# A change to a kernel

A Trainium2 kernel in Tile. Each change is traced through the code before it is run; then its result is given, and at the end why.

## The inputs

The reference program's inputs, by name, type and shape:

~~~text
L0_attn_x: float32 [8, 1024, 256]
L0_attn_W_kv_down: float32 [256, 128]
L0_attn_W_k_up: float32 [128, 256]
L0_attn_W_v_up: float32 [128, 256]
L0_attn_W_q: float32 [256, 256]
L0_attn_W_q_rope: float32 [256, 32]
L0_attn_W_k_rope: float32 [128, 32]
L0_attn_W_o: float32 [256, 256]
L0_ffn_wqkv: float32 [2, 256, 1536]
L0_ffn_q_scale: float32 [2, 64]
L0_ffn_k_scale: float32 [2, 64]
L0_ffn_wo: float32 [2, 512, 256]
L0_ffn_ln_g: float32 [2, 256]
L0_ffn_ln_b: float32 [2, 256]
L0_ffn_w1: float32 [2, 256, 1364]
L0_ffn_b1: float32 [2, 1364]
L0_ffn_w2: float32 [2, 682, 256]
L0_ffn_b2: float32 [2, 256]
~~~

## The kernel

This version passes the check below. Parts that the changes do not touch are left out, as marked.

~~~python
import itertools
import math
from contextlib import ExitStack
import numpy as np
import concourse.bass as bass
import concourse.tile as tile
from concourse import mybir
from concourse._compat import with_exitstack
from concourse.masks import make_identity
F32 = mybir.dt.float32
AF = mybir.ActivationFunctionType
ALU = mybir.AluOpType
AX = mybir.AxisListType
PSUM = bass.MemoryType.PSUM
P = 128
D = 256
T = 1024
NT = T // P
EPS = 1e-5
MASKED = 1e30
TOP = 3e38
NH, HD, DR = 16, 16, 32
NPAIR = NH // 2
KD = HD + DR
VW = HD + 1
SCALE = 1.0 / math.sqrt(HD + DR)
QS = -SCALE
LOW, HIGH = 1e-30, 1e10
TURN = 1e17
DEPTH, HEADS, DH, WINDOW = 2, 8, 64, 128
INNER = HEADS * DH
HID = int(D * 4 * 2 / 3)
HCH = [(i, min(P, HID - i)) for i in range(0, HID, P)]
NHC = len(HCH)
CH = 512
NCH = T // CH
class Evacuate:
    def __init__(self, nc, pattern):
        self.nc, self.pattern, self.n = nc, pattern, 0
    def __call__(self, out, in_):
        to = self.pattern[self.n % len(self.pattern)]
        self.n += 1
        if to == "v":
            self.nc.vector.tensor_copy(out, in_)
        else:
            self.nc.scalar.copy(out, in_)
# ... lines 47 to 74 left out
):
    nc = tc.nc
    B = x.shape[0]
    const = ctx.enter_context(tc.tile_pool(name="const", bufs=1))
    dram = ctx.enter_context(tc.tile_pool(name="dram", bufs=1, space=bass.MemoryType.DRAM))
    ident = const.tile([P, P], F32, name="ident")
    make_identity(nc, ident)
    half = const.tile([P, 16], F32, name="half")
    nc.gpsimd.memset(half, -0.5)
    x2d = [dram.tile([P, NT, D], F32, tag=f"x2d{b}", name=f"x2d{b}") for b in range(B)]
    def rsqrt(out_, in_, n):
        nc.gpsimd.tensor_tensor(out_, in_, half[:, :n], ALU.pow)
    def norm_transposed(xt, dst, off, wide, tag, small, psum, evac, b):
        norm_some(xt, NT, dst, off, wide, tag, small, psum, evac, b)
    def norm_some(xt, n, dst, off, wide, tag, small, psum, evac, b):
        mv = small.tile([P, n, 2], F32, tag="mv", name=f"mv{b}")
        for t in range(n):
            st = small.tile([P, 6], F32, tag="bnst", name=f"bnst{b}_{t}")
            nc.vector.bn_stats(st, xt[:, t, :])
            nc.vector.bn_aggr(mv[:, t, :], st)
        ve = small.tile([P, n], F32, tag="ve", name=f"ve{b}")
        nc.vector.tensor_scalar(ve, mv[:, :, 1], EPS, None, ALU.add)
        rstd = small.tile([P, n], F32, tag="rstd", name=f"rstd{b}")
        rsqrt(rstd, ve, n)
        for g in range(n // 4):
            xn = wide.tile([P, 4, D], F32, tag=tag, name=f"xn{b}_{g}")
# ... lines 101 to 105 left out
            for c in range(2):
                ps = psum.tile([P, 512], F32, tag="mm", name=f"psn{b}_{g}_{c}")
# ... lines 108 to 110 left out
    def mla(ctx: ExitStack, verdict):
        wp = ctx.enter_context(tc.tile_pool(name="w_mla", bufs=1))
        p1 = ctx.enter_context(tc.tile_pool(name="p1", bufs=1))
        even = ctx.enter_context(tc.tile_pool(name="even", bufs=1))
        xp = ctx.enter_context(tc.tile_pool(name="x_mla", bufs=3))
        odd = ctx.enter_context(tc.tile_pool(name="odd", bufs=1))
        late = ctx.enter_context(tc.tile_pool(name="late", bufs=1))
        small = ctx.enter_context(tc.tile_pool(name="small1", bufs=2))
        pscore = ctx.enter_context(tc.tile_pool(name="pscore", bufs=2, space=PSUM))
        pacc = ctx.enter_context(tc.tile_pool(name="pacc", bufs=1, space=PSUM))
        psum = ctx.enter_context(tc.tile_pool(name="psum1", bufs=2, space=PSUM))
        of = (even, odd)
        on_v, on_a = Evacuate(nc, "v"), Evacuate(nc, "a")
        HALF = [slice(n * 512, (n + 1) * 512) for n in range(2)]
        def load_x(b):
            xt = xp.tile([P, NT, D], F32, tag="x", name=f"x{b}")
            for g in range(2):
                nc.sync.dma_start(
                    xt[:, 4 * g : 4 * g + 4, :],
                    x[b, g * 512 : (g + 1) * 512].rearrange("(t p) d -> p t d", p=P),
                )
            return xt
        def times(out, w, rhs, start, stop):
            nc.tensor.matmul(out, w, rhs, start=start, stop=stop)
        def flip(out, t):
            nc.tensor.transpose(out, t, ident)
        first = load_x(0)
        wkvd = wp.tile([P, 2, P], F32, name="wkvd")
        nc.scalar.dma_start(wkvd, W_kv_down.rearrange("(c p) d -> p c d", p=P))
        wqrope = wp.tile([P, 2, DR], F32, name="wqrope")
        wkrope = wp.tile([P, DR], F32, name="wkrope")
        nc.scalar.dma_start(wqrope, W_q_rope.rearrange("(c p) d -> p c d", p=P))
        nc.scalar.dma_start(wkrope, W_k_rope)
        tab = wp.tile([P, 2, T], F32, name="tab")
        nc.scalar.dma_start(tab, rope_tab)
        wqnat = wp.tile([P, 2, D], F32, name="wqnat")
        nc.sync.dma_start(wqnat, W_q.rearrange("(c p) d -> p c d", p=P))
        wknat = wp.tile([P, D], F32, name="wknat")
        nc.sync.dma_start(wknat, W_k_up)
        wv = wp.tile([P, D], F32, name="wv")
        nc.sync.dma_start(wv, W_v_up)
        wout = late.tile([P, 2, D], F32, name="wout")
        nc.sync.dma_start(wout, W_o.rearrange("(c p) d -> p c d", p=P))
        wqr = wp.tile([P, 2, P], F32, name="wqr")
        wkr = wp.tile([P, 1, P], F32, name="wkr")
        HR = DR // 2
# ... lines 157 to 161 left out
        wq = wp.tile([P, 2, 2, 4, 2, HD], F32, name="wq")
        wk = wp.tile([P, 2, 4, 2, HD], F32, name="wk")
        mask = wp.tile([P, 2], F32, name="mask")
# ... lines 165 to 178 left out
        for i in range(2):
            t = of[i].tile([P, NT, NH * VW + 32 - VW], F32, name=f"v{i}")
# ... lines 181 to 183 left out
        ers = [late.tile([P, 1280 + 2048 * c], F32, name=f"er{c}") for c in range(2)]
        most = wp.tile([P, B * 12], F32, name="most")
        least = wp.tile([P, B * 12], F32, name="least")
        class Batch:
            def __init__(self, b):
                self.b = b
                self.sums = {}
            def load(self):
                self.x = load_x(self.b) if self.b else first
            def statistics(self, n, part):
                b = self.b
                if part == 0:
                    if n == 0:
                        self.found = []
                    self.mv = small.tile([P, 4, 2], F32, tag="mv", name=f"mv{b}_{n}")
                mv = self.mv
                st = small.tile([P, 2, 6], F32, tag="bnst", name=f"bnst{b}_{n}_{part}")
# ... lines 201 to 206 left out
                ve = small.tile([P, 4], F32, tag="ve", name=f"ve{b}_{n}")
                nc.vector.tensor_scalar(ve, mv[:, :, 1], EPS, None, ALU.add)
                rstd = small.tile([P, 4], F32, tag="rstd", name=f"rstd{b}_{n}")
                rsqrt(rstd, ve, 4)
                self.found.append((mv, rstd))
            def normalise(self, n, part):
                mv, rstd = self.found[n]
                if part == 0:
                    if n == 0:
                        self.xn = []
                    self.xn.append(p1.tile([P, 4, D], F32, tag="xn", name=f"xn{self.b}_{n}", bufs=3))
                xn = self.xn[n]
                for i in (2 * part, 2 * part + 1):
                    nc.vector.tensor_scalar(
                        xn[:, i, :], self.x[:, 4 * n + i, :], mv[:, i, 0:1], rstd[:, i : i + 1],
                        ALU.subtract, ALU.mult,
                    )
            def turn(self, n):
                if n == 0:
                    self.xnT = p1.tile([P, 2, T], F32, tag="xnT", name=f"xnT{self.b}")
                for c in range(2):
                    ps = psum.tile([P, 512], F32, tag="mm", name=f"psn{self.b}_{n}_{c}")
                    for i in range(4):
                        flip(ps[:, i * P : (i + 1) * P], self.xn[n][:, i, c * P : (c + 1) * P])
                    on_a(self.xnT[:, c, HALF[n]], ps)
            def dense(self, name, ws, rhs, n, c):
                if c == 0:
                    self.sums[name, n] = psum.tile([P, 512], F32, tag="mm", name=f"{name}{self.b}_{n}")
                ps = self.sums[name, n]
                times(ps, ws[c], rhs[c][:, HALF[n]], c == 0, c == len(ws) - 1)
                return self.sums.pop((name, n)) if c == len(ws) - 1 else None
            def down(self, n, c):
                if n == c == 0:
                    self.xnc = [self.xnT[:, 0, :], self.xnT[:, 1, :]]
                    self.ckvT = p1.tile([P, T], F32, tag="ckvT", name=f"ckvT{self.b}")
                ps = self.dense("psc", [wkvd[:, 0, :], wkvd[:, 1, :]], self.xnc, n, c)
                if ps is not None:
                    on_a(self.ckvT[:, HALF[n]], ps)
            def rope_q(self, n, c):
                if n == c == 0:
                    self.rq = p1.tile([P, T], F32, tag="rq", name=f"rq{self.b}")
                ps = self.dense("psrq", [wqr[:, 0, :], wqr[:, 1, :]], self.xnc, n, c)
                if ps is not None:
                    nc.vector.tensor_tensor(self.rq[:, HALF[n]], ps, tab[:, 0, HALF[n]], ALU.mult)
            def rope_k(self, n):
                if n == 0:
                    self.rk = p1.tile([P, T], F32, tag="rk", name=f"rk{self.b}")
                ps = self.dense("psrk", [wkr[:, 0, :]], [self.ckvT], n, 0)
                nc.vector.tensor_tensor(self.rk[:, HALF[n]], ps, tab[:, 1, HALF[n]], ALU.mult)
            def query(self, m, n, c):
                if m == 0 and n == 1 and c == 0:
                    self.q = of[self.b % 2].tile([P, 2, T], F32, tag="q", name=f"q{self.b}")
                ps = self.dense(f"psq{m}_", [wq[:, 0, m, :], wq[:, 1, m, :]], self.xnc, n, c)
                if ps is not None:
                    on_a(self.q[:, m, HALF[n]], ps)
            def keys(self, m, n):
                if n == 0:
                    if m == 0:
                        self.k = []
                    for e in range(2):
                        g = 2 * m + e
                        self.k.append(of[self.b % 2].tile([P, T], F32, tag=f"k{g}", name=f"k{self.b}_{g}"))
                ps = self.dense(f"psk{m}_", [wk[:, m, :]], [self.ckvT], n, 0)
                for e in range(2):
                    nc.scalar.activation(
                        self.k[2 * m + e][:, HALF[n]], ps, AF.Identity, scale=mask[:, e : e + 1]
                    )
            def value(self, g):
                self.v = vs[self.b % 2]
                ps = psum.tile([P, 512], F32, tag="mm", name=f"psv{self.b}_{g}")
                for i in range(2):
                    t = 2 * g + i
                    times(ps[:, i * D : (i + 1) * D], self.ckvT[:, t * P : (t + 1) * P], wv, True, True)
                on_v(
                    self.v[:, 2 * g : 2 * g + 2, : NH * VW].rearrange("p a (h d) -> p a h d", h=NH)[..., :HD],
                    ps.rearrange("p (a h d) -> p a h d", a=2, h=NH),
                )
            def block(self, c, kb):
                q0 = max(c * 512, kb * P)
                w = (c + 1) * 512 - q0
                at = 0
                for i in list(range(4 * c + 1)) + [4 * c + 1, 4 * c + 3, 4 * c + 2]:
                    if i == kb:
                        break
                    at += (c + 1) * 512 - max(c * 512, i * P)
                return q0, w, ers[c][:, at : at + w]
            def rotary(self, c, kb):
                q0, w, er = self.block(c, kb)
                ps = psum.tile([P, 512], F32, tag="mm", name=f"psR{self.b}_{c}_{kb}")
                times(ps[:, :w], self.rk[:, kb * P : (kb + 1) * P], self.rq[:, q0 : q0 + w], True, True)
                n = 12 * self.b + 8 * (1 - c) + kb
                nc.scalar.activation(er, ps[:, :w], AF.Exp, scale=SCALE, accum_out=most[:, n : n + 1])
                nc.vector.tensor_reduce(least[:, n : n + 1], er, AX.X, ALU.min)
                if q0 == kb * P:
                    nc.gpsimd.affine_select(
                        out=er[:, :P], in_=er[:, :P], pattern=[[1, P]],
                        compare_op=ALU.is_ge, fill=0.0, base=0, channel_multiplier=-1,
                    )
            def start(self):
                b = self.b
                self.onat = late.tile([P, NT, NH, HD], F32, tag="onat", name=f"onat{b}")
                self.rs = small.tile([P, NT, NH], F32, tag="rs", name=f"rs{b}")
                self.acc = {}
            def scores(self, key, parts):
                two = [pscore.tile([P, 2, 512], F32, tag="sc", name=f"sc{self.b}_{key}_{i}") for i in range(2)]
# ... lines 312 to 322 left out
                for i, sc in enumerate(two):
                    pt = late.tile([P, 2, 512], F32, tag="pt", name=f"pt{self.b}_{key}_{i}", bufs=6)
                    nc.scalar.activation(pt, sc, AF.Exp, scale=SCALE)
                    pts.append(pt)
                return pts
            def turned(self, parts, pts):
                c, g, kb = parts[0]
                _, w, er = self.block(c, kb)
                if len(parts) == 2 and parts[1][1] == g:
                    er = ers[c][:, sum(512 for i in range(4 * c + 1)) :][:, :512]
                    w = 512
                er = er.unsqueeze(1)
                for pt in pts:
                    t = pt.rearrange("p j (s w) -> p (j s) w", w=w)
                    nc.vector.tensor_tensor(t, t, er.to_broadcast([P, 1024 // w, w]), ALU.mult)
            def values(self, parts, pts):
                lo, ended = 0, []
                for c, g, kb in parts:
                    q0, w, _ = self.block(c, kb)
                    if kb == 0:
                        self.acc[g] = pacc.tile([P, 512], F32, tag=f"acc{g % 2}", name=f"acc{self.b}_{c}_{g}")
# ... lines 344 to 351 left out
                    if kb == 4 * c + 3:
                        oT = late.tile([P, 512], F32, tag="oaT", name=f"oaT{self.b}_{c}_{g}", bufs=2)
# ... lines 354 to 356 left out
            def finished(self, c, g, oT):
                ps = psum.tile([P, 4, 4, 32], F32, tag="mm", name=f"pst{self.b}_{c}_{g}")
                for i in range(4):
                    flip(ps[:, i].rearrange("p h d -> p (h d)"), oT[:, i * P : (i + 1) * P])
                r = self.rs[:, 4 * c : 4 * c + 4, 4 * g : 4 * g + 4]
                nc.vector.reciprocal(r, ps[:, :, :, HD])
                nc.vector.tensor_tensor(
                    self.onat[:, 4 * c : 4 * c + 4, 4 * g : 4 * g + 4, :], ps[:, :, :, :HD],
                    r.unsqueeze(3).to_broadcast([P, 4, 4, HD]), ALU.mult,
                )
            def out_turn(self, t):
                if t == 4:
                    self.oTs, self.adds = {}, {}
                elif t == 0:
                    verdict(self.rs.rearrange("p t h -> p (t h)"), f"a{self.b}")
                ps = psum.tile([P, 4, P], F32, tag="mm", name=f"pso{self.b}_{t}")
                for i in range(4):
                    flat = self.onat[:, t + i // 2].rearrange("p h d -> p (h d)")
                    flip(ps[:, i, :], flat[:, (i % 2) * P : (i % 2 + 1) * P])
                self.oTs[t] = late.tile([P, 4, P], F32, tag="oT", name=f"oT{self.b}_{t}", bufs=2)
                on_a(self.oTs[t], ps)
            def out_add(self, t, i):
                if i == 0:
                    self.adds[t] = psum.tile([P, 2, D], F32, tag="mm", name=f"psx{self.b}_{t}")
                ps = self.adds[t]
                for c in range(2):
                    times(ps[:, i], self.oTs[t][:, 2 * i + c, :], wout[:, c, :], c == 0, c == 1)
                if i == 1:
                    del self.oTs[t], self.adds[t]
                    two = slice(t, t + 2)
                    nc.vector.tensor_tensor(self.x[:, two, :], ps, self.x[:, two, :], ALU.add)
                    nc.sync.dma_start(x2d[self.b][:, two], self.x[:, two, :])
        beside = {}
        def at(step, who, name, *args):
            beside.setdefault(step, []).append((who, name, args))
# ... lines 392 to 431 left out
        def do(b, step, only=(-1, 0, 1)):
            for who, name, args in beside.get(step, []):
                if who in only and 0 <= b + who < B:
                    getattr(batches[b + who], name)(*args)
# ... lines 436 to 444 left out
        E = mybir.EngineType
# ... lines 446 to 465 left out
        ok = small.tile([P, 2, B * 12], F32, tag="okr", name="okr", bufs=1)
        nc.vector.tensor_scalar(ok[:, 0, :], most, TURN, None, ALU.is_le)
        nc.vector.tensor_scalar(ok[:, 1, :], least, 1 / TURN, None, ALU.is_ge)
        verdict.add(ok.rearrange("p m n -> p (m n)"), "turn")
    ST = CH // P
    NF = HID // P
    FULL = NF * P
    REST = HID - FULL
    def local(ctx: ExitStack, verdict):
        wa = ctx.enter_context(tc.tile_pool(name="w_att", bufs=1))
        small = ctx.enter_context(tc.tile_pool(name="small3", bufs=4))
        px = ctx.enter_context(tc.tile_pool(name="l_x", bufs=3))
        pxT = ctx.enter_context(tc.tile_pool(name="l_xT", bufs=2))
        p1 = ctx.enter_context(tc.tile_pool(name="l1", bufs=1))
        p2 = ctx.enter_context(tc.tile_pool(name="l2", bufs=2))
        ppair = [ctx.enter_context(tc.tile_pool(name="pair0", bufs=1, space=PSUM))]
        psum = ctx.enter_context(tc.tile_pool(name="psum3", bufs=2, space=PSUM))
        ppair.append(ctx.enter_context(tc.tile_pool(name="pair1", bufs=1, space=PSUM)))
        pacc = ctx.enter_context(tc.tile_pool(name="pacc3", bufs=1, space=PSUM))
        evac = Evacuate(nc, "a")
        ones = p1.tile([P, 32], F32, name="ones_l")
        nc.gpsimd.memset(ones, 1.0)
        rest_hid = p1.tile([P, CH], F32, name="rest_hid")
        nc.gpsimd.memset(rest_hid, 0.0)
        nc.gpsimd.memset(rest_hid[32:64], 1.0)
        stats = p1.tile([P, 2, B * DEPTH * NT], F32, name="stats")
        xs = [dram.tile([P, NT, D], F32, tag=f"xs{b}", name=f"xs{b}") for b in range(B)]
        ys = [dram.tile([T + 1, D], F32, tag=f"y{i}", name=f"y{i}") for i in range(3)]
        zero = p1.tile([1, P], F32, name="zero")
        nc.gpsimd.memset(zero, 0.0)
        for y in ys:
            nc.sync.dma_start(y[0:1, P:], zero)
        H = DH // 2
        def load_attention(l):
            w = {}
            w["qkv"] = wa.tile([P, 2, 3 * INNER], F32, tag="qkv", name=f"l_qkv{l}")
            nc.sync.dma_start(w["qkv"], wqkv[l].rearrange("(c p) e -> p c e", p=P))
            for name, src in (("cos", xpos_cos), ("sin", xpos_sin)):
                w[name] = wa.tile([P, NT, 2, DH], F32, tag=name, name=f"l_{name}{l}")
                nc.scalar.dma_start(w[name], src)
                f = wa.tile([P, 2, DH], F32, tag=f"f{name}", name=f"l_f{name}{l}")
                for i, sc_ in enumerate((q_scale, k_scale)):
                    if name == "cos":
                        nc.scalar.dma_start(f[:, i, :], sc_[l].partition_broadcast(P))
                    else:
                        nc.scalar.dma_start(f[:, i, :H], sc_[l, H:].partition_broadcast(P))
                        nc.scalar.dma_start(f[:, i, H:], sc_[l, :H].partition_broadcast(P))
                nc.vector.tensor_tensor(
                    w[name], w[name], f.unsqueeze(1).to_broadcast([P, NT, 2, DH]), ALU.mult
                )
            return w
        def load_o(l):
            w = wa.tile([P, 4, D], F32, tag="o", name=f"l_o{l}")
            for g in range(2):
                for j in range(4):
                    h = 4 * g + j
                    nc.sync.dma_start(
                        w[32 * j : 32 * j + 32, 2 * g : 2 * g + 2],
                        wo[l, h * DH : (h + 1) * DH].rearrange("(a p) e -> p a e", a=2),
                    )
            return w
        def load_mlp(l):
            w = {}
            w["1"] = wa.tile([P, 2, 2 * NF + 1, P], F32, tag="1", name=f"l_1{l}")
            w["b1"] = wa.tile([P, 2 * NF + 1], F32, tag="b1", name=f"l_b1{l}")
            w["2"] = wa.tile([P, NF + 1, D], F32, tag="2", name=f"l_2{l}")
            w["gain"] = wa.tile([P, 2], F32, tag="gain", name=f"l_g{l}")
            w["shift"] = wa.tile([P, 2], F32, tag="shift", name=f"l_s{l}")
# ... lines 534 to 563 left out
        def load_x2(b, n):
            xt = p1.tile([P, ST, D], F32, tag="x2", name=f"x2_{b}_{n}")
            nc.sync.dma_start(xt, x2d[b][:, ST * n : ST * n + ST])
            return xt
        def statistics(t, key):
            mv = small.tile([P, ST, 2], F32, tag="mv", name=f"mv{key}")
            for i in range(ST):
                st = small.tile([P, 6], F32, tag="bnst", name=f"bnst{key}_{i}")
                nc.vector.bn_stats(st, t[:, i, :])
                nc.vector.bn_aggr(mv[:, i, :], st)
            ve = small.tile([P, ST], F32, tag="ve", name=f"ve{key}")
            nc.vector.tensor_scalar(ve, mv[:, :, 1], EPS, None, ALU.add)
            rstd = small.tile([P, ST], F32, tag="rstd", name=f"rstd{key}")
            rsqrt(rstd, ve, ST)
            return mv, rstd
        def normalise(t, found):
            mv, rstd = found
            for i in range(ST):
                nc.vector.tensor_scalar(
                    t[:, i, :], t[:, i, :], mv[:, i, 0:1], rstd[:, i : i + 1], ALU.subtract, ALU.mult
                )
        def turn(dst, off, t, key, w=None):
            for c in range(2):
                ps = psum.tile([P, CH], F32, tag="mm", name=f"pst{key}_{c}")
                for i in range(ST):
                    nc.tensor.transpose(ps[:, i * P : (i + 1) * P], t[:, i, c * P : (c + 1) * P], ident)
                if w is None:
                    evac(dst[:, c, off : off + CH], ps)
                else:
                    nc.scalar.activation(
                        dst[:, c, off : off + CH], ps, AF.Identity, scale=w["gain"][:, c : c + 1],
                        bias=w["shift"][:, c : c + 1],
                    )
        def stream(b, l):
            xs_ = px.tile([P, NT, D], F32, tag="xs", name=f"xs{b}_{l}")
# ... lines 599 to 609 left out
            xT = pxT.tile([P, 2, T + 1], F32, tag="xT", name=f"xT{b}_{l}")
# ... lines 611 to 614 left out
        qT = p1.tile([P, 4, T], F32, name="qT")
        pairs = [pool.tile([P, 4, 2 * P], F32, name=f"pair{i}") for i, pool in enumerate(ppair)]
# ... lines 617 to 619 left out
        class Pass:
            def __init__(self, n, l, b, w, x_, xT):
                self.n, self.l, self.b, self.w, self.x_, self.xT = n, l, b, w, x_, xT
                self.y = ys[n % 3]
                self.hs, self.rot, self.vs, self.kTs, self.pts, self.oTs = {}, {}, {}, {}, {}, {}
            def key(self, i):
                return f"{self.b}_{self.l}_{i}"
            def left(self, i):
                return (self.xT[:, 0, 1 + i * P : 1 + (i + 1) * P], self.xT[:, 1, i * P : (i + 1) * P])
            def qk(self, i):
                key, w = self.key(i), self.w
                A, S = w["cos"], w["sin"]
# ... lines 632 to 638 left out
                sq = p1.tile([P, 2, HEADS, DH], F32, tag="sq", name=f"sq{key}")
                nc.scalar.activation(sq, qk, AF.Square)
                t1 = p1.tile([P, 2, HEADS, DH], F32, tag="t1", name=f"t1{key}", bufs=3)
                nc.vector.tensor_tensor(t1, qk, A[:, i].unsqueeze(2).to_broadcast([P, 2, HEADS, DH]), ALU.mult)
                t2 = p1.tile([P, 2, HEADS, DH], F32, tag="t2", name=f"t2{key}")
# ... lines 644 to 648 left out
                ss = small.tile([P, 2, HEADS], F32, tag="ss", name=f"ss{key}")
                nc.vector.tensor_reduce(ss, sq, AX.X, ALU.add)
                nc.vector.tensor_scalar(ss, ss, 1e-24, None, ALU.max)
                rn = small.tile([P, 2, HEADS], F32, tag="rn", name=f"rn{key}")
# ... lines 653 to 656 left out
            def v(self, i):
                key = self.key(i)
                pv = psum.tile([P, INNER], F32, tag="mm", name=f"pv{key}")
                for c in range(2):
                    nc.tensor.matmul(
                        pv, self.left(i)[c], self.w["qkv"][:, c, 2 * INNER :], start=(c == 0), stop=(c == 1)
                    )
                self.vs[i] = p1.tile([P, INNER], F32, tag="v", name=f"v{key}", bufs=6)
                evac(self.vs[i], pv)
            def transposes(self, i, n):
# ... lines 667 to 669 left out
                else:
                    dst = self.kTs[i] = p1.tile([P, 4, P], F32, tag="kT", name=f"kT{key}", bufs=2)
                ps = psum.tile([P, 4, P], F32, tag="mm", name=f"psq{key}_{n}")
# ... lines 673 to 678 left out
            def scores(self, i, g):
# ... lines 680 to 695 left out
                pt = p1.tile([P, 4, 2 * P], F32, tag="pt", name=f"pt{key}", bufs=5)
                nc.scalar.activation(pt[:, :, : n * P], flat[:, :, : n * P], AF.Exp, scale=-1.0)
                nc.gpsimd.affine_select(
                    out=pt[:, :, :P], in_=pt[:, :, :P], pattern=[[0, 4], [1, P]],
# ... lines 700 to 707 left out
            def values(self, i, turn):
                vs, pts = self.vs, self.pts
                if turn == 0:
                    self.o = pacc.tile([P, 2, 4, P], F32, tag="acc", name=f"o{self.key(i)}")
# ... lines 712 to 733 left out
            def divide(self, i):
                key, oTs, o = self.key(i), self.oTs, self.o
                s = o[:, :, 2, :]
                rs = p2.tile([P, 2, P], F32, tag="lrs", name=f"rs{key}")
                nc.vector.reciprocal(rs, s)
                if i % 2 == 0:
                    oTs[i // 2] = p2.tile([P, 4, 2 * P], F32, tag="oT", name=f"oT{key}")
# ... lines 741 to 747 left out
            def output(self, n):
# ... lines 749 to 751 left out
                ps = psum.tile([P, 2, D], F32, tag="mm", name=f"psw{key}_{n}")
# ... lines 753 to 764 left out
                if o == 0:
                    self.hs[m - 1] = p2.tile([P, ST, D], F32, tag="h", name=f"h{key}_{m - 1}")
# ... lines 767 to 772 left out
        def look_at_chunk(k):
            if k < len(chunks):
                n, m = chunks[k]
                found[k] = statistics(made[n].hs[m], f"h{made[n].key(m)}")
        def norm_chunk(k):
            if k < len(chunks):
                n, m = chunks[k]
                normalise(made[n].hs[m], found.pop(k))
        def turn_chunk(k, w):
            if k < len(chunks):
                n, m = chunks[k]
                ds[k] = p2.tile([P, 2, CH], F32, tag="d", name=f"d{made[n].key(m)}")
                turn(ds[k], 0, made[n].hs.pop(m), f"h{made[n].key(m)}", w)
        def mlp():
# ... lines 787 to 793 left out
            for k, (q, n) in enumerate(chunks):
# ... lines 795 to 797 left out
                def up(i):
                    ps = psum.tile([P, CH], F32, tag="mm", name=f"ag{key}_{i}")
                    for c in range(2):
                        nc.tensor.matmul(ps, w["1"][:, c, i, :], d[:, c, :], start=(c == 0), stop=(c == 1))
                    return ps
                hid = p1.tile([P, NF, CH], F32, tag="hid", name=f"hid{key}")
                for i in range(NF):
                    gate = up(2 * i + 1)
                    a = up(2 * i)
                    ge = p2.tile([P, CH], F32, tag="ge", name=f"ge{key}_{i}")
                    nc.scalar.activation(ge, gate, AF.Gelu, bias=w["b1"][:, 2 * i + 1 : 2 * i + 2])
                    nc.vector.scalar_tensor_tensor(
                        hid[:, i, :], a, w["b1"][:, 2 * i : 2 * i + 1], ge, ALU.add, ALU.mult
# ... lines 811 to 813 left out
                ge = p2.tile([P, CH], F32, tag="ge", name=f"ge{key}_{NF}")
                last = slice(2 * NF, 2 * NF + 1)
                nc.scalar.activation(
                    ge[:REST], both[64 : 64 + REST], AF.Gelu, bias=w["b1"][64 : 64 + REST, last]
                )
                nc.vector.scalar_tensor_tensor(
# ... lines 820 to 825 left out
                for g in range(ST // 2):
                    two = slice(ST * n + 2 * g, ST * n + 2 * g + 2)
                    ps = psum.tile([P, 2, D], F32, tag="mm", name=f"psy{key}_{g}")
# ... lines 829 to 850 left out
        LAG = 11
        windows = len(passes) * NT
        streams = {}
        def ahead(n):
            if n < len(passes):
                l, b = passes[n]
                if n not in streams:
                    streams[n] = stream(b, l)
                return next(streams[n])
# ... lines 860 to 866 left out
        def each(step, name, back, *args):
            j = step - back
            if 0 <= j < windows:
                n, i = divmod(j, NT)
                getattr(made[n], name)(i, *args)
        E = mybir.EngineType
        with tc.manual_schedule(engines={E.PE, E.DVE, E.Activation, E.Pool}):
            for step in range(windows + LAG):
                n, i = divmod(step, NT)
                if step < windows and i == 0:
                    l, b = passes[n]
                    if n and b == 0:
                        o = w["o"]
                        w = load_attention(l)
                        w["o"] = o
                    made[n] = Pass(n, l, b, w, *ready.pop(n))
                late = step < windows and n and i == 0 and b == 0
                attend = step < windows and not late
                end = windows + 2 <= step < windows + 4
                each(step, "transposes", 2, 0)
                each(step, "values", 4, 0)
                each(step, "scores", 3, 0)
                each(step, "transposes", 2, 1)
                if attend:
                    each(step, "qk", 0)
                else:
                    for _ in range(1 + end):
                        next(units, None)
                each(step, "scores", 3, 1)
                each(step, "values", 4, 1)
                if attend:
                    each(step, "v", 0)
                    if step >= LAG:
                        next(units, None)
                j = step - 6
                if 0 <= j < windows and j % 2 == 0:
                    made[j // NT].output(j % NT // 2)
                elif 0 <= j < windows - 1 and (j + 1) % (B * NT) == 0:
                    w["o"] = load_o(passes[(j + 1) // NT][0])
                if step >= LAG - 2 and not end:
                    next(units, None)
                if late:
                    each(step, "qk", 0)
                    each(step, "v", 0)
                if i >= NT - 5 and step < windows:
                    got = ahead(n + 1)
                    if got:
                        ready[n + 1] = got
            for _ in units:
                pass
        ok = p1.tile([P, 2, B * DEPTH * NT], F32, name="okl")
        for m, top in enumerate((HIGH, 1 / LOW)):
            nc.vector.tensor_scalar(ok[:, m, :], stats[:, m, :], top, None, ALU.is_le)
        verdict.add(ok.rearrange("p m n -> p (m n)"), "local")
    def general_mla(ctx: ExitStack):
        wp = ctx.enter_context(tc.tile_pool(name="w_mla", bufs=1))
        xp = ctx.enter_context(tc.tile_pool(name="x_mla", bufs=2))
        p1 = ctx.enter_context(tc.tile_pool(name="p1", bufs=1))
        p2 = ctx.enter_context(tc.tile_pool(name="p2", bufs=2))
        small = ctx.enter_context(tc.tile_pool(name="small1", bufs=4))
        psum = ctx.enter_context(tc.tile_pool(name="psum1", bufs=3, space=PSUM))
        evac = Evacuate(nc, "va")
        def load_x(b):
            xt = xp.tile([P, NT, D], F32, tag="x", name=f"x{b}")
            for g in range(2):
                nc.sync.dma_start(
                    xt[:, 4 * g : 4 * g + 4, :],
                    x[b, g * 512 : (g + 1) * 512].rearrange("(t p) d -> p t d", p=P),
                )
            return xt
        xt = load_x(0)
        wkvd = wp.tile([P, 2, P], F32, name="wkvd")
        nc.sync.dma_start(wkvd, W_kv_down.rearrange("(c p) d -> p c d", p=P))
        wqa = wp.tile([P, 2, P], F32, name="wqa")
        wqb = wp.tile([P, 2, P], F32, name="wqb")
        wka = wp.tile([P, P], F32, name="wka")
        wkb = wp.tile([P, P], F32, name="wkb")
        wq = wp.tile([P, 2, NPAIR, P], F32, name="wq")
        wk = wp.tile([P, NPAIR, P], F32, name="wk")
        for t in (wqa, wqb, wka, wkb, wq, wk):
            nc.gpsimd.memset(t, 0.0)
        HR = DR // 2
# ... lines 949 to 970 left out
        cosT = wp.tile([P, T], F32, name="cosT")
        nc.sync.dma_start(cosT, rope_cos)
        sinT = wp.tile([P, T], F32, name="sinT")
        nc.sync.dma_start(sinT, rope_sin)
        wv = wp.tile([P, D], F32, name="wv")
        nc.sync.dma_start(wv, W_v_up)
        wout = wp.tile([P, 2, D], F32, name="wout")
        nc.sync.dma_start(wout, W_o.rearrange("(c p) d -> p c d", p=P))
        mask = wp.tile([P, T], F32, name="mask")
# ... lines 980 to 984 left out
        def rope(dst, wa, wb, rhs, scale, name):
            k = len(rhs)
            for n in range(2):
                cols = slice(n * 512, (n + 1) * 512)
                parts = []
                for w, tab, s in ((wa, cosT, "a"), (wb, sinT, "b")):
                    ps = psum.tile([P, 512], F32, tag="mm", name=f"ps{name}{s}{n}")
                    for c in range(k):
                        nc.tensor.matmul(ps, w[c], rhs[c][:, cols], start=(c == 0), stop=(c == k - 1))
                    r = p2.tile([P, 512], F32, tag=f"rope{s}", name=f"r{name}{s}{n}", bufs=1)
# ... lines 995 to 997 left out
        for b in range(B):
            xnT = p2.tile([P, 2, T], F32, tag="xnT", name=f"xnT{b}")
            norm_transposed(xt, xnT, 0, p2, "xn", small, psum, evac, f"a{b}")
            ckvT = p2.tile([P, T], F32, tag="ckvT", name=f"ckvT{b}")
            for n in range(2):
                cols = slice(n * 512, (n + 1) * 512)
                ps = psum.tile([P, 512], F32, tag="mm", name=f"psc{b}_{n}")
# ... lines 1005 to 1007 left out
            rq = p2.tile([P, T], F32, tag="rq", name=f"rq{b}")
            rope(rq, [wqa[:, 0, :], wqa[:, 1, :]], [wqb[:, 0, :], wqb[:, 1, :]],
                 [xnT[:, 0, :], xnT[:, 1, :]], QS, f"q{b}_")
            rk = p2.tile([P, T], F32, tag="rk", name=f"rk{b}")
            rope(rk, [wka], [wkb], [ckvT], 1.0, f"k{b}_")
            v = p2.tile([P, NT, D], F32, tag="v", name=f"v{b}")
            for g in range(NT // 2):
                ps = psum.tile([P, 512], F32, tag="mm", name=f"psv{b}_{g}")
# ... lines 1016 to 1022 left out
            onat = p1.tile([P, NT, D], F32, tag="onat", name=f"onat{b}")
            for pr in range(NPAIR):
                qp = p2.tile([P, T], F32, tag="qp", name=f"qp{b}_{pr}")
                kp = p2.tile([P, T], F32, tag="kp", name=f"kp{b}_{pr}")
                for n in range(2):
                    cols = slice(n * 512, (n + 1) * 512)
                    ps = psum.tile([P, 512], F32, tag="mm", name=f"psk{b}_{pr}_{n}")
                    nc.tensor.matmul(ps, wk[:, pr, :], ckvT[:, cols], start=True, stop=True)
                    nc.vector.tensor_tensor(kp[:, cols], ps, rk[:, cols], ALU.add)
                    ps = psum.tile([P, 512], F32, tag="mm", name=f"psq{b}_{pr}_{n}")
# ... lines 1033 to 1037 left out
                acc = psum.tile([P, NT, 2, HD], F32, tag="acc", name=f"acc{b}_{pr}", bufs=1)
                sums = small.tile([P, NT, 2], F32, tag="sums", name=f"sums{b}_{pr}")
                for qt in range(NT):
                    nk = (qt + 1) * P
                    scs = []
                    for j in range(2):
                        rows = slice(64 * j, 64 * j + KD)
                        sc = psum.tile([P, T], F32, tag="big", name=f"sc{b}_{pr}_{qt}_{j}", bufs=2)
# ... lines 1046 to 1051 left out
                    for j, sc in enumerate(scs):
                        h = 2 * pr + j
                        key = f"{b}_{h}_{qt}"
                        pt = p2.tile([P, T], F32, tag="p", name=f"p{key}", bufs=3)
                        low = small.tile([P, 1], F32, tag="low", name=f"low{key}")
# ... lines 1057 to 1060 left out
                        nc.scalar.activation(
                            pt[:, :nk], pt[:, :nk], AF.Exp, bias=low, scale=-1.0,
                            accum_out=sums[:, qt, j : j + 1],
                        )
                        for g0 in range(0, qt + 1, 4):
                            g1 = min(qt + 1, g0 + 4)
                            ps = psum.tile([P, 512], F32, tag="mm", name=f"pst{key}_{g0}")
# ... lines 1068 to 1072 left out
                            pT = p2.tile([P, 512], F32, tag="pT", name=f"pT{key}_{g0}", bufs=4)
# ... lines 1074 to 1079 left out
                rs = small.tile([P, NT, 2], F32, tag="rs", name=f"rs{b}_{pr}")
# ... lines 1081 to 1085 left out
            for t in range(NT):
                ps = psum.tile([P, 512], F32, tag="mm", name=f"pso{b}_{t}")
                for c in range(2):
                    nc.tensor.transpose(ps[:, c * P : (c + 1) * P], onat[:, t, c * P : (c + 1) * P], ident)
                oT = p2.tile([P, 2, P], F32, tag="oT", name=f"oT{b}_{t}")
                evac(oT.rearrange("p c t -> p (c t)"), ps[:, :D])
                ps = psum.tile([P, 512], F32, tag="mm", name=f"psx{b}_{t}")
# ... lines 1093 to 1098 left out
    def load_layer(l, wf):
        w = {}
        w["qkv"] = wf.tile([P, 2, 3 * INNER], F32, name=f"wqkv{l}")
        w["o"] = wf.tile([P, INNER // P, D], F32, name=f"wo{l}")
        w["1"] = wf.tile([P, 2, 2 * HID], F32, name=f"w1_{l}")
        w["2"] = wf.tile([P, NHC, D], F32, name=f"w2_{l}")
# ... lines 1105 to 1111 left out
        w["g"] = wf.tile([P, 2], F32, name=f"lng{l}")
        w["b"] = wf.tile([P, 2], F32, name=f"lnb{l}")
        w["b2"] = wf.tile([P, 2], F32, name=f"b2_{l}")
        w["b1"] = wf.tile([P, 2, NHC], F32, name=f"b1_{l}")
# ... lines 1116 to 1128 left out
    def load_tables(wf, tmp):
        raw = {}
        for name, src in (("cos", xpos_cos), ("sin", xpos_sin)):
            raw[name] = tmp.tile([P, NT, 2, DH], F32, name=f"x{name}")
            nc.sync.dma_start(raw[name], src)
        H = DH // 2
        for l in range(DEPTH):
            s = tmp.tile([P, 2, DH], F32, name=f"sc{l}")
            r = tmp.tile([P, 2, DH], F32, name=f"scr{l}")
# ... lines 1138 to 1141 left out
            for name, f in (("cos", s), ("sin", r)):
                W[l][name] = wf.tile([P, NT, 2, DH], F32, name=f"{name}{l}")
# ... lines 1144 to 1146 left out
    def general_local(ctx: ExitStack):
        p1 = ctx.enter_context(tc.tile_pool(name="f1", bufs=1))
        p2 = ctx.enter_context(tc.tile_pool(name="f2", bufs=2))
        p3 = ctx.enter_context(tc.tile_pool(name="f3", bufs=3))
        small = ctx.enter_context(tc.tile_pool(name="small2", bufs=4))
        psum = ctx.enter_context(tc.tile_pool(name="psum2", bufs=3, space=PSUM))
        evac = Evacuate(nc, "va")
        mask = p1.tile([P, 2, WINDOW], F32, name="mask2")
# ... lines 1155 to 1163 left out
        ones = p1.tile([P, P], F32, name="ones")
        nc.gpsimd.memset(ones, 1.0)
        mean = p1.tile([P, P], F32, name="mean")
        nc.gpsimd.memset(mean, 1.0 / D)
        def load_x2(b):
            xt = p2.tile([P, NT, D], F32, tag="x2", name=f"x2_{b}")
            nc.sync.dma_start(xt, x2d[b])
            return xt
        def stream(name):
            t = p3.tile([P, 2, T + 1], F32, tag="xT", name=name)
            nc.gpsimd.memset(t[:, 1, 0:1], 0.0)
            return t
        def window(l, b, w, xT, before):
            key = f"{b}_{l}_{w}"
            A, S = W[l]["cos"], W[l]["sin"]
            lhs = (xT[:, 0, 1 + w * P : 1 + (w + 1) * P], xT[:, 1, w * P : (w + 1) * P])
            qk = psum.tile([P, 2, HEADS, DH], F32, tag="big", name=f"qk{key}", bufs=2)
# ... lines 1181 to 1186 left out
            pv = psum.tile([P, INNER], F32, tag="mm", name=f"pv{key}")
# ... lines 1188 to 1191 left out
            v = p3.tile([P, INNER], F32, tag="v", name=f"v{key}")
            evac(v, pv)
            qn = p2.tile([P, 2, HEADS, DH], F32, tag="qn", name=f"qn{key}")
            nc.scalar.activation(qn, qk, AF.Square)
            ss = small.tile([P, 2, HEADS], F32, tag="ss", name=f"ss{key}")
            nc.vector.tensor_reduce(ss, qn, AX.X, ALU.add)
            nc.vector.tensor_scalar(ss, ss, 1e-24, None, ALU.max)
            rn = small.tile([P, 2, HEADS], F32, tag="rn", name=f"rn{key}")
            rsqrt(rn.rearrange("p i h -> p (i h)"), ss.rearrange("p i h -> p (i h)"), 2 * HEADS)
            nc.vector.tensor_tensor(qn, qk, rn.unsqueeze(3).to_broadcast([P, 2, HEADS, DH]), ALU.mult)
            rot = p2.tile([P, 2, HEADS, DH], F32, tag="rot", name=f"rot{key}")
# ... lines 1203 to 1205 left out
            t2 = p1.tile([P, 2, HEADS, DH], F32, tag="t2", name=f"t2{key}")
            H = DH // 2
# ... lines 1208 to 1214 left out
            for i, pool in ((0, p2), (1, p3)):
                ps = psum.tile([P, 4, P], F32, tag="mm", name=f"psq{key}_{i}")
# ... lines 1217 to 1219 left out
                t = pool.tile([P, 4, P], F32, tag="qT" if i == 0 else "kT", name=f"qkT{key}_{i}")
# ... lines 1221 to 1226 left out
            acc = psum.tile([P, HEADS, DH], F32, tag="acc", name=f"acc{key}", bufs=1)
            sums = small.tile([P, HEADS], F32, tag="wsums", name=f"sums{key}")
            for g in range(2):
                sc = psum.tile([P, 4, 2, WINDOW], F32, tag="big", name=f"sc{key}_{g}", bufs=2)
                pt = p2.tile([P, 4, 2, WINDOW], F32, tag="p", name=f"p{key}_{g}")
                for i in range(4):
# ... lines 1233 to 1238 left out
                    low = small.tile([P, 1], F32, tag="wlow", name=f"low{key}_{h}")
# ... lines 1240 to 1243 left out
                    nc.scalar.activation(
                        pt[:, i, first:], pt[:, i, first:], AF.Exp, bias=low, scale=-1.0,
                        accum_out=sums[:, h : h + 1],
                    )
                per = 4 // len(blocks)
                for i0 in range(0, 4, per):
                    ps = psum.tile([P, 4, P], F32, tag="mm", name=f"pst{key}_{g}_{i0}")
# ... lines 1251 to 1253 left out
                    pT = p3.tile([P, 4, P], F32, tag="pT", name=f"pT{key}_{g}_{i0}")
# ... lines 1255 to 1261 left out
            rs = small.tile([P, HEADS], F32, tag="wrs", name=f"rs{key}")
            nc.vector.reciprocal(rs, sums)
            o = p1.tile([P, HEADS, DH], F32, tag="o", name=f"o{key}")
            nc.vector.tensor_tensor(o, acc, rs.unsqueeze(2).to_broadcast([P, HEADS, DH]), ALU.mult)
            return (kT, v), o.rearrange("p h d -> p (h d)")
        def attention(l, b, xT):
            xA = stream(f"xA{b}_{l}")
            kv = None
            for n in range(NCH):
                oT = p1.tile([P, 4, CH], F32, tag="oT", name=f"oT{b}_{l}_{n}")
                for i in range(CH // P):
                    kv, o = window(l, b, n * (CH // P) + i, xT, kv)
                    ps = psum.tile([P, 4, P], F32, tag="mm", name=f"pso{b}_{l}_{n}_{i}")
# ... lines 1275 to 1278 left out
                for m in range(2):
                    ps = psum.tile([P, CH], F32, tag="mm", name=f"psw{b}_{l}_{n}_{m}")
# ... lines 1281 to 1287 left out
        def mlp(l, b, xA):
            xM = stream(f"xM{b}_{l}")
            w = W[l]
            for n in range(NCH):
                key = f"{b}_{l}_{n}"
                h = (xA[:, 0, 1 + n * CH : 1 + (n + 1) * CH], xA[:, 1, n * CH : (n + 1) * CH])
                mu = psum.tile([P, CH], F32, tag="mm", name=f"mu{key}")
                for c in range(2):
                    nc.tensor.matmul(mu, mean, h[c], start=(c == 0), stop=(c == 1))
                d = p1.tile([P, 2, CH], F32, tag="d", name=f"d{key}")
                dd = p1.tile([P, 2, CH], F32, tag="t2", name=f"dd{key}")
# ... lines 1299 to 1301 left out
                var = psum.tile([P, 4], F32, tag="mm", name=f"var{key}")
# ... lines 1303 to 1308 left out
                ve = small.tile([P, 4], F32, tag="wve", name=f"ve{key}")
                nc.vector.tensor_scalar(ve, var, EPS, None, ALU.add)
                rstd = small.tile([P, 4], F32, tag="wrstd", name=f"rstd{key}")
                rsqrt(rstd, ve, 4)
                diag = p1.tile([P, 4, P], F32, tag="o", name=f"diag{key}")
                for t in range(4):
                    nc.vector.tensor_scalar(diag[:, t, :], ident, rstd[:, t : t + 1], None, ALU.mult)
                rb = psum.tile([P, CH], F32, tag="mm", name=f"rb{key}")
# ... lines 1317 to 1322 left out
                hid = p1.tile([P, NHC, CH], F32, tag="hid", name=f"hid{key}")
                for i, (h0, m) in enumerate(HCH):
                    ag = psum.tile([P, 2, CH], F32, tag="big", name=f"ag{key}_{i}", bufs=2)
# ... lines 1326 to 1331 left out
                    ge = p2.tile([P, CH], F32, tag="ge", name=f"ge{key}_{i}")
                    nc.scalar.activation(ge[:m], ag[:m, 1, :], AF.Gelu, bias=w["b1"][:m, 1, i : i + 1])
                    nc.vector.scalar_tensor_tensor(
                        hid[:m, i, :], ag[:m, 0, :], w["b1"][:m, 0, i : i + 1], ge[:m], ALU.add, ALU.mult
                    )
                cols = slice(1 + n * CH, 1 + (n + 1) * CH)
                for o in range(2):
                    ps = psum.tile([P, CH], F32, tag="mm", name=f"psy{key}_{o}")
# ... lines 1340 to 1349 left out
        for b in range(B):
# ... lines 1351 to 1355 left out
            for g in range(NT // 2):
                ps = psum.tile([P, 2, D], F32, tag="mm", name=f"psf{b}_{g}")
# ... lines 1358 to 1373 left out
    good = const.tile([P, 16], F32, name="good")
    nc.gpsimd.memset(good, 1.0)
    class Verdict:
        def __init__(self):
            self.n = 0
        def add(self, ok, name):
            nc.vector.tensor_reduce(good[:, self.n : self.n + 1], ok, AX.X, ALU.min)
            self.n += 1
        def __call__(self, r, name):
            ok = const.tile([P, r.shape[1]], F32, tag="ok", name=f"ok{name}", bufs=1)
            nc.vector.tensor_scalar(ok, r, LOW, None, ALU.is_ge)
            nc.vector.scalar_tensor_tensor(ok, r, HIGH, ok, ALU.is_le, ALU.mult)
            self.add(ok, name)
# ... lines 1387 to 1391 left out
    bad = const.tile([P, 1], F32, name="bad")
    nc.vector.tensor_reduce(bad, good, AX.X, ALU.min)
    nc.vector.tensor_scalar(bad, bad, -1.0, 1.0, ALU.mult, ALU.add)
    column = const.tile([P, 1], F32, name="column")
    nc.gpsimd.memset(column, 1.0)
    count = const.tile([1, 1], mybir.dt.int32, name="count")
    with tc.tile_pool(name="psum_v", bufs=1, space=PSUM) as psum:
        ps = psum.tile([1, 1], F32, name="psbad")
# ... lines 1400 to 1402 left out
    with tc.If(taken > 0):
        with ExitStack() as one:
            general_mla(one)
        with ExitStack() as weights:
            for l in range(DEPTH):
                load_layer(l, weights.enter_context(tc.tile_pool(name=f"w_ffn{l}", bufs=1)))
            tables = weights.enter_context(tc.tile_pool(name="tables", bufs=1))
            with tc.tile_pool(name="rawtables", bufs=1) as tmp:
# ... lines 1411 to 1438 left out
_INS = [
# ... lines 1440 to 1444 left out
def _build(inputs):
# ... lines 1446 to 1448 left out
    for name, a in [(n, inputs[n]) for n in _INS] + list(_tables().items()):
        a = np.ascontiguousarray(a)
        arrays[f"in_{name}_dram"] = a
        args.append(
            nc.dram_tensor(f"in_{name}_dram", a.shape, mybir.dt.from_np(a.dtype), kind="ExternalInput").ap()
        )
    shape = arrays["in_L0_attn_x_dram"].shape
    args.append(nc.dram_tensor("out_0_dram", shape, F32, kind="ExternalOutput").ap())
# ... lines 1457 to 1459 left out
def kernel(**inputs):
    from concourse.bass_utils import run_bass_kernel_spmd as run
    nc, arrays = _build(inputs)
    r = run(nc, [arrays], core_ids=[0])
    return r.results[0]["out_0_dram"]
~~~

## The check

Each version is built for the chip and then run in the instruction-level simulator with its race detector on. The run must end, and the outputs must be finite and agree with the reference within bounds. A version can fail by a data race, a semaphore race, a deadlock, NaN or inf, wrong values, a read of memory that it has not written, or a refusal by the build. The simulator fills memory that was never written with NaN and refuses most reads of bytes that still belong to an earlier tile. Tile gives a tile its slot at its first write; tiles of one tag take their slots in the order in which the code first writes them, while other ready work may be reordered; a deadlock over slots is found when the kernel is built.

## Change 1, to the kernel above

~~~diff
--- before.py
+++ after.py
@@ -491,6 +491,8 @@
         stats = p1.tile([P, 2, B * DEPTH * NT], F32, name="stats")
         xs = [dram.tile([P, NT, D], F32, tag=f"xs{b}", name=f"xs{b}") for b in range(B)]
         ys = [dram.tile([T + 1, D], F32, tag=f"y{i}", name=f"y{i}") for i in range(3)]
+        spot = p1.tile([1, 2], F32, name="spot")
+        nc.gpsimd.memset(spot, 0.0)
         zero = p1.tile([1, P], F32, name="zero")
         nc.gpsimd.memset(zero, 0.0)
         for y in ys:
@@ -893,6 +895,7 @@
                     for _ in range(1 + end):
                         next(units, None)
                 each(step, "scores", 3, 1)
+                nc.scalar.activation(spot[:, 1:], spot[:, :1], AF.Gelu)
                 each(step, "values", 4, 1)
                 if attend:
                     each(step, "v", 0)
@@ -905,6 +908,7 @@
                     w["o"] = load_o(passes[(j + 1) // NT][0])
                 if step >= LAG - 2 and not end:
                     next(units, None)
+                nc.scalar.activation(spot[:, 1:], spot[:, :1], AF.Exp)
                 if late:
                     each(step, "qk", 0)
                     each(step, "v", 0)
~~~

### Trace

1. The diff, hunk by hunk.
- Hunk 1, in `local`: new SBUF tile `spot`, [1, 2] fp32, pool `l1` (`bufs=1`), its own tag; GpSimd `memset(spot, 0.0)`.
- Hunk 2: after `each(step, "scores", 3, 1)`, a ScalarE `Gelu` reads `spot[:, :1]` and writes `spot[:, 1:]`, once per step.
- Hunk 3: before `if late:`, a ScalarE `Exp` on the same operands, once per step.
- No PSUM bank, DRAM tile or hand-written semaphore appears.

2. Is anything read before it is written? Both activations read element 0 of partition 0, bytes 0 to 3. The `memset(spot, 0.0)` covers bytes 0 to 7 and is traced before the `manual_schedule` block. Tile records the read-after-write from GpSimd to ScalarE and emits the semaphore wait itself. In the same way it orders `memset(zero, 0.0)` ahead of `dma_start(y[0:1, P:], zero)`. Byte 0 has its writer under the name `spot`.

3. Are the operands legal? Input and output are [1, 1] fp32 in SBUF, starting at partition 0. The output starts at byte offset 4. The Trainium skill, page "SBUF — State Buffer", requires a start at a multiple of the element size, and 4 meets that for fp32. ScalarE reads and writes SBUF; GpSimd writes SBUF only here. Bytes 0 to 3 and 4 to 7 do not overlap.

4. Values by trip. `NT` = 8 and `windows = len(passes) * NT`, so the loop runs `windows + 11` steps.
- Step 0: `scores` has j = -3 and does nothing; Gelu(0) = 0 goes to element 1, then Exp(0) ≈ 1.
- Step 12: `scores` emits its `Exp` into `pt`, then Gelu; `values` and `v` follow, MLP units are drawn, then the new Exp.
- Last step, `windows + 10`: every `each` is out of range; the two new instructions still run.
Element 0 stays 0 throughout, because only `spot[:, 1:]` is written. Every result is finite, and no printed line reads element 1.

5. Do the repeated writes to element 1 race? All come from ScalarE, two per step, with no reader between them. The dependence is write-after-write on one engine; Tile tracks it through the access history of `spot` and places whatever wait it needs. After the memset no other engine names `spot`, so the only cross-engine edge is the one of step 2.

6. Can the new instructions close a cycle? Under `manual_schedule(engines={E.PE, E.DVE, E.Activation, E.Pool})` they are traced between existing ScalarE work. The Gelu follows the `pt` Exp of `scores` and precedes the `evac(self.vs[i], pv)` copy of `v`. The Exp follows the MLP unit and, on a `late` step, precedes `activation(sq, qk, AF.Square)`. Each depends on the memset and on the previous write to `spot`, both earlier in code order. The memset depends on no work inside the loop. `spot` takes its slot once, at the memset, and no second tile of that tag asks for it. The dependences all point backwards in program order, and the relative order of the existing instructions is unchanged.

7. Can the function switches spoil a neighbour? The Trainium skill, page "ScalarE: Activation LUTs", warns that a function missing from the active set gives wrong results without a fault. It also states that the compiler back end places a load before every activation that needs one. Gelu and Exp are both already used in `local`: `activation(ge, gate, AF.Gelu, ...)` and `activation(pt[...], ..., AF.Exp, scale=-1.0)`. The number of sets is therefore unchanged; only the positions and count of loads move. The accumulator uses in the printed code, `accum_out=most[...]` and `accum_out=sums[...]`, lie in `mla` and the general paths, outside this loop.

8. Space. `spot` holds 8 bytes per partition before padding, reserved on all 128 partitions, one small slot. The total of `local` cannot be formed: `load_mlp`, `mlp`, `output`, `scores`, `stream`, `transposes` and `values` are partly left out, and nothing is assumed of them. PSUM stays at pair0 2, psum3 2, pair1 2 and pacc3 2 banks, 8 in all.

9. Weighing. The printed lines show no fault certain on any schedule. The riskiest new access is the first read of `spot[:, :1]` at step 0, closed by `nc.gpsimd.memset(spot, 0.0)`. A remaining possibility is a build refusal for SBUF space, which needs the pools to be within one small slot of the limit. The outputs do not depend on `spot`; the change moves table loads and is meant to keep results. The forecast is a pass.

Verdict before the run: it passes the check (chance of passing: 91 in 100).

### Result

The version passed the check. It also gave the right result on a Trainium2 chip.

## Why change 1 passed

A near version produced NaN or inf:

~~~text
NonfiniteError: dt.float32@spot_8356_set:[[1, 1], [1, 1]]_acted has 1 nonfinite elements, 100%
~~~

From that version to this one:

~~~diff
--- before.py
+++ after.py
@@ -492,5 +492,5 @@
         xs = [dram.tile([P, NT, D], F32, tag=f"xs{b}", name=f"xs{b}") for b in range(B)]
         ys = [dram.tile([T + 1, D], F32, tag=f"y{i}", name=f"y{i}") for i in range(3)]
-        spot = p1.tile([1, 1], F32, name="spot")
+        spot = p1.tile([1, 2], F32, name="spot")
         nc.gpsimd.memset(spot, 0.0)
         zero = p1.tile([1, P], F32, name="zero")
@@ -896,5 +896,5 @@
                         next(units, None)
                 each(step, "scores", 3, 1)
-                nc.scalar.activation(spot, spot, AF.Gelu)
+                nc.scalar.activation(spot[:, 1:], spot[:, :1], AF.Gelu)
                 each(step, "values", 4, 1)
                 if attend:
@@ -909,5 +909,5 @@
                 if step >= LAG - 2 and not end:
                     next(units, None)
-                nc.scalar.activation(spot, spot, AF.Exp)
+                nc.scalar.activation(spot[:, 1:], spot[:, :1], AF.Exp)
                 if late:
                     each(step, "qk", 0)
~~~

The place that could break is the value the two added activations feed themselves. Here both read `spot[:, :1]` and write `spot[:, 1:]`. Element 0 is written once, by `nc.gpsimd.memset(spot, 0.0)`, so every Gelu sees 0 and gives 0, and every Exp sees 0 and gives about 1.

The near version has a [1, 1] `spot` with `activation(spot, spot, AF.Gelu)` and `activation(spot, spot, AF.Exp)` in place, so each step maps s to exp(gelu(s)). By hand (not run), the steps end at about 1, 2.3, 10 and 2e4. The Exp of the fifth step, step 4, overflows fp32, and the loop runs `windows + LAG` steps with `LAG = 11`. The message fits: the result of an activation on `spot_8356_set`, a single element, is nonfinite. It does not name the function; the arithmetic above points to the Exp, since Gelu of these finite positive values does not exceed its input.

The deciding rule comes from the message: the simulator stops on a nonfinite activation result even in a tile that no output uses. No printed line passes `spot` to an output, so on a chip the near version would likely still give right results (not run). The separate input element keeps this version finite on every trip.

The trace in hindsight. Step 4 decided it: element 0 stays 0 because only `spot[:, 1:]` is written, which is the very line that differs from the near version. Step 8's bank counts for `pairs` and `pacc` agree with the printed shapes; it formed no SBUF total, because lines are left out, as it said. Step 6 rested on an assumed reading of `manual_schedule`, and step 4's account of step 12 on the partly left-out `scores` and `mlp`. The result settles the doubt over SBUF space: the build took the extra slot. The right result on the chip shows that the added function switches spoiled no neighbour in that run.

To carry over. When a dummy activation is added inside a loop only to switch the function on ScalarE, check whether its output is its next input, and if so iterate the value by hand over the trips. An in-place Gelu and Exp pair starting from 0 overflows within five steps, and the simulator stops on it although no output uses the tile.
